# A change to a kernel

A Trainium2 kernel in raw Bass. Each change is traced through the code before it is run; then its result is given, and at the end why.

## The inputs

From the reference program:

~~~python
kernel_name = 'mk_adaln_ffn_d1_seqx_r8_0ed05b'
~~~

The reference program's inputs, by name, type and shape:

~~~text
x: float32 [2, 512, 128]
cond_512: float32 [2, 64]
L0_cond_down_project: float32 [128, 32]
L0_cond_down_gamma: float32 [64, 32]
L0_cond_down_beta: float32 [64, 32]
L0_cond_up_project: float32 [32, 128]
L0_cond_up_gamma: float32 [64, 128]
L0_cond_up_beta: float32 [64, 128]
L0_ffn_gate_W: float32 [8, 128]
L0_ffn_w1_e: float32 [8, 128, 512]
L0_ffn_w3_e: float32 [8, 128, 512]
L0_ffn_w2_e: float32 [8, 512, 128]
L0_ffn_w1_s: float32 [8, 128, 64]
L0_ffn_w3_s: float32 [8, 128, 64]
L0_ffn_w2_s: float32 [8, 64, 128]
~~~

## The kernel

This version passes the check below. Parts that the changes do not touch are left out, as marked.

~~~python
from contextlib import ExitStack
import concourse.bass as bass
from concourse import mybir
F32 = mybir.dt.float32
F32R = mybir.dt.float32r
BF16 = mybir.dt.bfloat16
I32 = mybir.dt.int32
U32 = mybir.dt.uint32
ALU = mybir.AluOpType
ACT = mybir.ActivationFunctionType
AX = mybir.AxisListType.X
P = 128
TOPK = 2
RING = 4
AHEAD = 3
RAW = 3
LO_ON_VECTOR = (0, 3, 6)
def build(nc, x, x_cols, params, w13, w2, out):
    B, S, D = x.shape
    T = B * S
    TT = T // P
    TB = S // P
    E = w13.shape[1] - 1
    F = w13.shape[2] // 2
    FC = F // P
    H = 32
    C = 64
    SHARED = E
    UNITS = B * FC
    NT = TOPK * TT + E - 1
    NTP = NT + NT % 2
    PAIRS = TOPK * TT
    ALPHA = 0.5
    GATE_SHARED = ALPHA / E
    MODS = 2 * H + 2 * D
    AT_MODS, AT_COND, AT_DOWN, AT_UP = 0, MODS, MODS + B, MODS + B + H
    AT_GATE = AT_UP + D
    assert D == P and S == F == 512 and UNITS == 8 and NT == 23 and AT_GATE + E == params.shape[1]
    with ExitStack() as ctx:
        def sb(name, shape, dt=F32):
            return ctx.enter_context(nc.sbuf_tensor(name, shape, dt))
        def psum(name, shape, dt=F32):
            return ctx.enter_context(nc.psum_tensor(name, shape, dt))
        def sem(name):
            return ctx.enter_context(nc.semaphore(name))
        x2_rows = nc.dram_tensor("x2_rows", [T, 2 * D], F32R, kind="Internal").ap()
        sum_b = nc.dram_tensor("sum_b", [T + P, D], F32, kind="Internal").ap()
        sums = [out, sum_b]
        raw = sb("raw", [P, RAW, 3 * F])
        w13_hi = sb("w13_hi", [P, E + 1, 2 * F], F32R)
        w13_lo = sb("w13_lo", [P, E + 1, 2 * F], F32R)
        w2_parts = sb("w2_parts", [P, E + 1, FC, 2, D], F32R)
        pr = sb("pr", [P, params.shape[1]])
        xT = sb("xT", [P, T])
        x_tok = sb("x_tok", [P, TT, D])
        cond_wide = sb("cond_wide", [C, B, P])
        w_down = sb("w_down", [P, B, H])
        w_up = sb("w_up", [H, B, D])
        small = sb("small", [P, T])
        inner = small[0:H]
        yT = small[:, 0:S]
        x2T = sb("x2T", [P, T])
# ... lines 63 to 67 left out
        zeros = sb("zeros", [P, D])
        warm = sb("warm", [P, 512], BF16)
        desc = sb("desc", [P, E])
        thresholds = sb("thresholds", [P, TT])
# ... lines 72 to 75 left out
        before = sb("before", [P, P], BF16)
        ones = sb("ones", [P, P], BF16)
        top = sb("top", [P, TOPK, TT])
        below = sb("below", [P, TOPK, TT, E])
# ... lines 80 to 84 left out
        exps = sb("exps", [P, TT, E])
# ... lines 86 to 112 left out
        hh = sb("hh", [P, 2, F], F32R)
        hl = sb("hl", [P, 2, F], F32R)
        y_main = small[:, S:S + 2 * D].rearrange("p (s d) -> p s d", s=2)
        y = small[:, S + 2 * D:S + 4 * D].rearrange("p (s d) -> p s d", s=2)
        shared_rows = xT[:].rearrange("p (j d) -> p j d", d=D)
        gu = psum("gu", [P, 4, 512])
        hT = psum("hT", [P, 2, 512])
        px = psum("px", [P, 512])
        py = psum("py", [P, 512])
        params_in, x_in, rows_in = sem("params_in"), sem("x_in"), sem("rows_in")
        raw_in = [sem(f"raw_in{r}") for r in range(RAW)]
        raw_free = [sem(f"raw_free{r}") for r in range(RAW)]
        consts, consts_step, warm_ready = sem("consts"), sem("consts_step"), sem("warm_ready")
        hi_done = sem("hi_done")
        lo_vector, lo_pool = sem("lo_vector"), sem("lo_pool")
# ... lines 128 to 133 left out
        logits_done, below_done, second_done, exps_done = (
            sem("logits_done"), sem("below_done"), sem("second_done"), sem("exps_done"))
# ... lines 136 to 138 left out
        g_done, u_done, silu_done, h_done = sem("g_done"), sem("u_done"), sem("silu_done"), sem("h_done")
        hh_done, hl_done = sem("hh_done"), sem("hl_done")
        yT_done, yT_copied, y_turned, shared_done = (
            sem("yT_done"), sem("yT_copied"), sem("y_turned"), sem("shared_done"))
# ... lines 143 to 147 left out
        block = ctx.enter_context(nc.Block())
        def expert_at(n):
            return SHARED if n == 0 else n - 1
        def tile_loop(eng, first, last, step):
            rounds = (last - first + 1) // RING
            with eng.Fori(0, rounds) as i:
                for k in range(RING):
                    step(RING * i + (first + k), i + (first + k) // RING, (first + k) % RING)
            for t in range(first + RING * rounds, last + 1):
                step(t, t // RING, t % RING)
        @block.sync
        def _(sp):
            sp.dma_start(pr[:], params).then_inc(params_in, 16)
            sp.dma_start(xT[:], x_cols).then_inc(x_in, 16)
            for n in range(E + 1):
                if n >= RAW:
                    sp.wait_ge(raw_free[n % RAW], n // RAW)
                sp.dma_start(raw[:, n % RAW, 0:2 * F], w13[:, expert_at(n)]).then_inc(raw_in[n % RAW], 16)
                sp.dma_start(raw[:, n % RAW, 2 * F:3 * F], w2[:, expert_at(n)]).then_inc(raw_in[n % RAW], 16)
                if n == 2:
                    sp.dma_start(x_tok[:], x.rearrange("b (j p) d -> p (b j) d", p=P)).then_inc(rows_in, 16)
                    sp.wait_ge(consts, 1)
                    sp.dma_start(out[T:T + P], zeros[:]).then_inc(zeros_set, 16)
                    sp.dma_start(sum_b.rearrange("(a p) d -> p a d", p=P),
                                 zeros[:].unsqueeze(1).to_broadcast([P, TT + 1, D])).then_inc(zeros_set, 16)
                if n in (STORE_AFTER, STORE_AFTER + 1):
                    b = n - STORE_AFTER
                    sp.wait_ge(rows_done, b + 1)
                    sp.dma_start(x2_rows.rearrange("(j p) d -> p j d", p=P)[:, TB * b:TB * b + TB].bitcast(F32),
                                 x2_parts[:, TB * b:TB * b + TB].rearrange("p j k d -> p j (k d)").bitcast(F32)
                                 ).then_inc(x2_stored, 16)
            for b in range(B):
                sp.wait_ge(shared_done, b + 1)
                sp.dma_start(out[S * b:S * b + S].rearrange("(j p) d -> p j d", p=P),
                             shared_rows[:, TB * b:TB * b + TB]).then_inc(sums_set, 16)
            sp.wait_ge(sums_set, 16 * B)
            sp.wait_ge(zeros_set, 16 * 2)
            sp.wait_ge(x2_stored, 16 * B)
        @block.gpsimd
        def _(pool):
            nc.gpsimd.memset(warm[:], 0.0).then_inc(warm_ready, 1)
            nc.gpsimd.memset(ident[:], 0.0).then_inc(consts_step, 1)
            nc.gpsimd.memset(before[:], 0.0).then_inc(consts_step, 1)
            nc.gpsimd.memset(ones[:], 1.0).then_inc(consts_step, 1)
            pool.wait_ge(consts_step, 3)
            nc.gpsimd.affine_select(out=ident[:], in_=ident[:], compare_op=ALU.not_equal, fill=1.0,
                                    base=0, pattern=[[-1, P]], channel_multiplier=1).then_inc(consts_step, 1)
            nc.gpsimd.affine_select(out=before[:], in_=before[:], compare_op=ALU.is_ge, fill=1.0,
                                    base=0, pattern=[[-1, P]], channel_multiplier=1).then_inc(consts_step, 1)
            pool.wait_ge(consts_step, 5)
            nc.gpsimd.tensor_copy(ident_r[:], ident[:]).then_inc(consts_step, 1)
            for ap, pattern, start, per_partition in (
                (desc[:], [[-1, E]], E, 0),
# ... lines 201 to 205 left out
            ):
                nc.gpsimd.iota(ap, pattern=pattern, base=start, channel_multiplier=per_partition,
                               allow_small_or_imprecise_dtypes=True).then_inc(consts_step, 1)
            pool.wait_ge(consts_step, 12)
            nc.gpsimd.memset(zeros[:], 0.0).then_inc(consts, 1)
            for n in range(E + 1):
                if n not in LO_ON_VECTOR:
                    e, r = expert_at(n), n % RAW
                    pool.wait_ge(hi_done, n + 1)
                    nc.gpsimd.tensor_tensor(w13_lo[:, e], raw[:, r, 0:2 * F], w13_hi[:, e].bitcast(F32),
                                            ALU.subtract).then_inc(lo_pool, 1)
                    nc.gpsimd.tensor_tensor(
                        w2_parts[:, e, :, 1], raw[:, r, 2 * F:3 * F].rearrange("p (c d) -> p c d", c=FC),
                        w2_parts[:, e, :, 0].bitcast(F32), ALU.subtract).then_inc(lo_pool, 1)
                    pool.wait_ge(lo_pool, 2 * sum(m not in LO_ON_VECTOR for m in range(n + 1)))
                    nc.gpsimd.sem_inc(raw_free[r], 1)
            def gather(t):
                if t >= RING:
                    pool.wait_ge(xT_done, t - RING + 1)
                nc.gpsimd.indirect_dma_start(
                    out=xg[:, t % RING], out_offset=None, in_=x2_rows,
                    in_offset=bass.IndirectOffsetOnAxis(ap=src_idx[:, t:t + 1], axis=0),
                ).then_inc(gathered[t % RING], 16)
            def scatter_add(t):
                pool.wait_ge(y_out, t + 1)
                if t >= 2:
                    pool.wait_ge(scattered[t % 2], 16 * (t // 2))
                nc.gpsimd.indirect_dma_start(
                    out=sums[t % 2], out_offset=bass.IndirectOffsetOnAxis(ap=dst_idx[:, t:t + 1], axis=0),
                    in_=y[:, t % 2], in_offset=None, compute_op=ALU.add,
                ).then_inc(scattered[t % 2], 16)
            pool.wait_ge(x2_stored, 16 * B)
            pool.wait_ge(src_ready, 1)
            for t in range(RING):
                gather(t)
            pool.wait_ge(dst_ready, 1)
            pool.wait_ge(zeros_set, 16 * 2)
            pool.wait_ge(sums_set, 16 * B)
            for t in range(RING, RING + AHEAD):
                gather(t)
            for t in range(NT):
                if t + RING + AHEAD < NT:
                    gather(t + RING + AHEAD)
                scatter_add(t)
            pool.wait_ge(scattered[0], 16 * ((NT + 1) // 2))
            pool.wait_ge(scattered[1], 16 * (NT // 2))
            pool.dma_start(out[0:T], sum_b[0:T], accum_op=ALU.add,
                           max_dma_last_dim=8192).then_inc(merged, 16)
            pool.wait_ge(merged, 16)
        @block.scalar
        def _(act):
            def weights_hi(n):
                e, r = expert_at(n), n % RAW
                act.wait_ge(raw_in[r], 32 * (n // RAW + 1))
                nc.scalar.activation(w13_hi[:, e], raw[:, r, 0:2 * F], ACT.Copy)
                nc.scalar.activation(w2_parts[:, e, :, 0], raw[:, r, 2 * F:3 * F].rearrange(
                    "p (c d) -> p c d", c=FC), ACT.Copy).then_inc(hi_done, 1)
            def silu_g(n, s):
                act.wait_ge(g_done, n + 1)
                nc.scalar.activation(silu[:, s], gu[:, s], ACT.Silu).then_inc(silu_done, 1)
            def rows_out(b):
                act.wait_ge(rows_turned, b + 1)
                nc.scalar.activation(x2_parts[:, TB * b:TB * b + TB].rearrange("p j k d -> p (j k d)"),
                                     hT[:].rearrange("p k c -> p (k c)"), ACT.Copy).then_inc(rows_done, 1)
            def unit_hi(u):
                act.wait_ge(h_done, u + 1)
                nc.scalar.activation(hh[:, u % 2], h[:, u % 2], ACT.Copy).then_inc(hh_done, 1)
            def yT_out(b):
                act.wait_ge(yT_done, b + 1)
                if b:
                    act.wait_ge(y_turned, b)
                nc.scalar.activation(yT, hT[:, 0], ACT.Copy).then_inc(yT_copied, 1)
            weights_hi(0)
            for b in range(B):
                act.wait_ge(inner_done, b + 1)
                nc.scalar.activation(inner[:, S * b:S * b + S], gu[0:H, 2 + b], ACT.Relu).then_inc(relu_done, 1)
            for b in range(B):
                act.wait_ge(x2_done, b + 1)
                nc.scalar.activation(x2h[:, S * b:S * b + S], x2T[:, S * b:S * b + S], ACT.Copy).then_inc(x2h_done, 1)
            act.wait_ge(below_done, 1)
            nc.scalar.activation(exps[:], below[:, 0], ACT.Exp).then_inc(exps_done, 1)
            weights_hi(1)
            rows_out(0)
            act.wait_ge(second_done, 1)
            nc.scalar.activation(exp_second[:], top[:, 1], ACT.Exp).then_inc(exps_done, 1)
            silu_g(0, 0)
            rows_out(1)
            weights_hi(2)
            for u in range(1, UNITS):
                unit_hi(u - 1)
                silu_g(u, u % 2)
                if u == FC + 1:
                    yT_out(0)
                if u + 2 <= E:
                    weights_hi(u + 2)
            def split_x(t, s):
                act.wait_ge(xT_done, t + 1)
                nc.scalar.activation(xs[:, s].rearrange("p k q -> p (k q)"), px[:, 0:2 * P],
                                     ACT.Copy).then_inc(xs_done, 1)
            def split_h(t, s):
                act.wait_ge(hT_done, t + 1)
                nc.scalar.activation(hh[:, s], hT[:, s], ACT.Copy).then_inc(hh_done, 1)
            def y_first(t, s):
                act.wait_ge(y_done, t + 1)
                nc.scalar.activation(y_main[:, s], py[:, 0:D], ACT.Copy).then_inc(y_main_done, 1)
            split_x(0, 0)
            unit_hi(UNITS - 1)
            silu_g(UNITS, 0)
            split_x(1, 1)
            yT_out(1)
            def step(t, turn, r):
                s = r % 2
                silu_g(UNITS + t, s)
                split_x(t + 1, 1 - s)
                split_h(t - 1, 1 - s)
                if not isinstance(t, int) or t >= 2:
                    y_first(t - 2, s)
            step(1, 0, 1)
            step(2, 0, 2)
            tile_loop(act, 3, NT - 2, step)
            silu_g(UNITS + NT - 1, (NT - 1) % 2)
            split_h(NT - 2, (NT - 2) % 2)
            y_first(NT - 3, (NT - 3) % 2)
# ... lines 329 to 332 left out
        def _(dve):
            tt, ts, stt = nc.vector.tensor_tensor, nc.vector.tensor_scalar, nc.vector.scalar_tensor_tensor
            reduce = nc.vector.tensor_reduce
            steps = [0]
            def step_on(ins, wait=True):
                steps[0] += 1
                ins.then_inc(step_done, 1)
                if wait:
                    dve.wait_ge(step_done, steps[0])
            def wide(a):
                return a.unsqueeze(2).to_broadcast([P, TT, E])
            def weights_lo(n):
                e, r = expert_at(n), n % RAW
                dve.wait_ge(hi_done, n + 1)
                tt(w13_lo[:, e], raw[:, r, 0:2 * F], w13_hi[:, e].bitcast(F32), ALU.subtract).then_inc(lo_vector, 1)
                tt(w2_parts[:, e, :, 1], raw[:, r, 2 * F:3 * F].rearrange("p (c d) -> p c d", c=FC),
                   w2_parts[:, e, :, 0].bitcast(F32), ALU.subtract).then_inc(raw_free[r], 1)
            def unit_mix(u):
                dve.wait_ge(u_done, u + 1)
                dve.wait_ge(silu_done, u + 1)
                stt(h[:, u % 2], silu[:, u % 2], GATE_SHARED, gu[:, 2 + u % 2], ALU.mult, ALU.mult).then_inc(h_done, 1)
            def unit_lo(u):
                dve.wait_ge(hh_done, u + 1)
                tt(hl[:, u % 2], h[:, u % 2], hh[:, u % 2].bitcast(F32), ALU.subtract).then_inc(hl_done, 1)
            def shared_out(b):
                dve.wait_ge(y_turned, b + 1)
                tt(shared_rows[:, TB * b:TB * b + TB], py[:].rearrange("p (j d) -> p j d", j=TB),
                   x_tok[:, TB * b:TB * b + TB], ALU.add).then_inc(shared_done, 1)
            dve.wait_ge(params_in, 16)
            nc.vector.tensor_copy(cond_wide[:], pr[0:C, AT_COND:AT_COND + B].unsqueeze(2).to_broadcast([C, B, P])
                                  ).then_inc(cond_ready, 1)
            dve.wait_ge(mods_done, 1)
            tt(w_down[:], gu[:, 0:2, 0:H], pr[:, AT_DOWN:AT_DOWN + H].unsqueeze(1).to_broadcast([P, B, H]),
               ALU.mult).then_inc(scaled, 1)
            tt(w_up[:], gu[0:H, 0:2, 2 * H:2 * H + D], pr[0:H, AT_UP:AT_UP + D].unsqueeze(1).to_broadcast([H, B, D]),
               ALU.mult).then_inc(scaled, 1)
            dve.wait_ge(scaled, 1)
            tt(w_down[:], w_down[:], gu[:, 0:2, H:2 * H], ALU.add).then_inc(down_ready, 1)
            dve.wait_ge(scaled, 2)
            tt(w_up[:], w_up[:], gu[0:H, 0:2, 2 * H + D:2 * H + 2 * D], ALU.add).then_inc(up_ready, 1)
            step_on(nc.vector.memset(base[:], 0.0), wait=False)
            weights_lo(0)
            dve.wait_ge(x_in, 16)
            for b in range(B):
                dve.wait_ge(adapted, b + 1)
                tt(x2T[:, S * b:S * b + S], hT[:, b], xT[:, S * b:S * b + S], ALU.add).then_inc(x2_done, 1)
            for b in range(B):
                dve.wait_ge(x2h_done, b + 1)
                tt(x2l[:, S * b:S * b + S], x2T[:, S * b:S * b + S], x2h[:, S * b:S * b + S].bitcast(F32),
                   ALU.subtract).then_inc(x2l_done, 1)
            dve.wait_ge(consts, 1)
            desc_w = desc[:].unsqueeze(1).to_broadcast([P, TT, E])
            def pick(k, logits, signal):
                step_on(reduce(top[:, k], logits, AX, ALU.max))
                tt(below[:, k], logits, wide(top[:, k]), ALU.subtract).then_inc(signal, 1)
                dve.wait_ge(signal, 1)
                step_on(stt(cand[:], below[:, k], 0.0, desc_w, ALU.is_equal, ALU.mult))
                step_on(reduce(best[:], cand[:], AX, ALU.max))
                step_on(tt(chosen[:, k], cand[:], wide(best[:]), ALU.is_equal))
            dve.wait_ge(logits_done, 1)
            pick(0, px[:, 0:TT * E].rearrange("p (j e) -> p j e", e=E), below_done)
            step_on(stt(left[:], chosen[:, 0], -1e30, below[:, 0], ALU.mult, ALU.add))
            pick(1, left[:], second_done)
            tt(sel[:], chosen[:, 0], chosen[:, 1], ALU.add).then_inc(sel_done, 1)
            unit_mix(0)
            dve.wait_ge(exps_done, 1)
            step_on(reduce(total[:], exps[:], AX, ALU.add))
            step_on(nc.vector.reciprocal(gates[:, 0], total[:]))
            dve.wait_ge(exps_done, 2)
            step_on(tt(gates[:, 1], gates[:, 0], exp_second[:], ALU.mult))
            step_on(ts(gates[:], gates[:], 1.0 - ALPHA, None, ALU.mult))
            unit_lo(0)
            dve.wait_ge(places_done, 1)
            step_on(tt(filled[:], px[:, TT * E:TT * E + E].unsqueeze(2).to_broadcast([P, E, TT]),
                       thresholds[:].unsqueeze(1).to_broadcast([P, E, TT]), ALU.is_gt))
# ... lines 408 to 415 left out
            step_on(nc.vector.tensor_copy(pos[:], pos_f[:]))
            step_on(ts(in_tile[:], pos[:], P - 1, None, ALU.bitwise_and), wait=False)
            step_on(ts(tile_at[:], pos[:], P.bit_length() - 1, None, ALU.logical_shift_right))
            unit_lo(1)
            step_on(tt(hot_tile[:], tile_at[:].unsqueeze(2).to_broadcast([P, PAIRS, NTP]),
                       tile_iota[:].unsqueeze(1).to_broadcast([P, PAIRS, NTP]), ALU.is_equal), wait=False)
            for k in range(TOPK):
# ... lines 423 to 426 left out
            unit_mix(2)
            step_on(tt(spread[:], hot_tile[:].unsqueeze(2).to_broadcast([P, PAIRS, 3, NTP]),
                       payload[:].bitcast(F32).unsqueeze(3).to_broadcast([P, PAIRS, 3, NTP]), ALU.mult), wait=False)
            unit_lo(2)
            for k in range(TOPK):
                tt(hot_slot[:, TT * k:TT * k + TT], in_tile[:, TT * k:TT * k + TT].unsqueeze(2).to_broadcast([P, TT, P]),
                   slot_iota[:].unsqueeze(1).to_broadcast([P, TT, P]), ALU.is_equal).then_inc(hot_done, 1)
# ... lines 434 to 436 left out
                       base[:, 3, 4:].unsqueeze(1).to_broadcast([P, NTP, E]), ALU.is_ge))
            step_on(reduce(expert_of[:], passed[:], AX, ALU.add))
            ts(tile_expert[:], expert_of[:], float(E - 1), None, ALU.min).then_inc(experts_ready, 1)
            unit_lo(3)
            weights_lo(LO_ON_VECTOR[1])
            unit_mix(4)
            dve.wait_ge(dispatched, 1)
            step_on(nc.vector.tensor_copy(slot_info[:], px[:, 0:3 * NTP].rearrange("p (c t) -> p c t", c=3)))
            ts(src_idx[:], slot_info[:, 0], -1.0, 0.0, ALU.add, ALU.max).then_inc(src_ready, 1)
            step_on(tt(slot_gate[:], slot_info[:, 1], slot_info[:, 2], ALU.add), wait=False)
            step_on(ts(empty[:], slot_info[:, 0], 0.0, dump_row[:, 0:1], ALU.is_equal, ALU.mult))
            stt(dst_idx[:], slot_info[:, 0], -1.0, empty[:], ALU.add, ALU.add).then_inc(dst_ready, 1)
            dve.wait_ge(rows_in, 16)
            for u in range(5, UNITS):
                unit_lo(u - 1)
                unit_mix(u)
                if u == FC + 1:
                    shared_out(0)
                if u == FC + 1:
                    weights_lo(LO_ON_VECTOR[2])
            def mix(t, s):
                dve.wait_ge(u_done, UNITS + t + 1)
                dve.wait_ge(silu_done, UNITS + t + 1)
                stt(h[:, s], silu[:, s], slot_gate[:, bass.ds(t, 1)], gu[:, 2 + s], ALU.mult,
                    ALU.mult).then_inc(h_done, 1)
            def split_h(t, s):
                dve.wait_ge(hh_done, UNITS + t + 1)
                tt(hl[:, s], hT[:, s], hh[:, s].bitcast(F32), ALU.subtract).then_inc(hl_done, 1)
            def y_rows(t, s, sent):
                dve.wait_ge(y_main_done, t + 1)
                if sent is not None:
                    dve.wait_ge(scattered[s], 16 * sent)
                tt(y[:, s], y_main[:, s], py[:, D:2 * D], ALU.add).then_inc(y_out, 1)
            unit_lo(UNITS - 1)
            mix(0, 0)
            mix(1, 1)
            shared_out(1)
            split_h(0, 0)
            for t in (2, 3):
                mix(t, t % 2)
                split_h(t - 1, (t - 1) % 2)
                y_rows(t - 2, t % 2, None)
            def step(t, turn, r):
                s = r % 2
                mix(t, s)
                split_h(t - 1, 1 - s)
                y_rows(t - 2, s, RING // 2 * turn + r // 2 - 1)
            tile_loop(dve, 4, NT - 1, step)
            split_h(NT - 1, (NT - 1) % 2)
            for t in (NT - 2, NT - 1):
                y_rows(t, t % 2, t // 2)
        @block.tensor
        def _(pe):
# ... lines 490 to 496 left out
            i.then_inc(mods_done, 1)
            pe.wait_ge(x_in, 16)
            pe.wait_ge(down_ready, 1)
            for b in range(B):
                mm(gu[0:H, 2 + b], w_down[:, b], xT[:, S * b:S * b + S], start=True, stop=True).then_inc(inner_done, 1)
            pe.wait_ge(up_ready, 1)
            for b in range(B):
# ... lines 504 to 510 left out
            def unit1(u):
                b, c, s = u // FC, u % FC, u % 2
                pe.wait_ge(x2l_done, b + 1)
                if u >= 2:
                    pe.wait_ge(h_done, u - 1)
                tokens = slice(S * b, S * b + S)
                for part, done in ((0, g_done), (1, u_done)):
                    cols = slice(F * part + P * c, F * part + P * c + P)
                    acc = gu[:, 2 * part + s]
                    mm(acc, w13_hi[:, SHARED, cols], x2h[:, tokens], start=True, stop=False)
                    mm(acc, w13_hi[:, SHARED, cols], x2l[:, tokens], start=False, stop=False)
                    mm(acc, w13_lo[:, SHARED, cols], x2h[:, tokens], start=False, stop=True).then_inc(done, 1)
            def unit2(u):
                b, c, s = u // FC, u % FC, u % 2
                pe.wait_ge(hl_done, u + 1)
                if u == FC:
                    pe.wait_ge(yT_copied, 1)
                hi, lo = w2_parts[:, SHARED, c, 0], w2_parts[:, SHARED, c, 1]
                mm(hT[:, 0], hi, hh[:, s], start=(c == 0), stop=False)
                mm(hT[:, 0], lo, hh[:, s], start=False, stop=False)
                i = mm(hT[:, 0], hi, hl[:, s], start=False, stop=(c == FC - 1))
                if c == FC - 1:
                    i.then_inc(yT_done, 1)
            def turn_y(b):
                pe.wait_ge(yT_copied, b + 1)
                for j in range(TB):
                    i = nc.tensor.transpose(py[:, P * j:P * j + P], yT[:, P * j:P * j + P], ident[:])
                i.then_inc(y_turned, 1)
            def turn_rows(b):
                pe.wait_ge(x2l_done, b + 1)
                if b:
                    pe.wait_ge(rows_done, b)
                for j in range(TB):
                    for k, part in enumerate((x2h, x2l)):
                        i = nc.tensor.transpose(
                            hT[:, j // 2, 256 * (j % 2) + P * k:256 * (j % 2) + P * k + P].bitcast(F32R),
                            part[:, S * b + P * j:S * b + P * j + P], ident_r[:])
                i.then_inc(rows_turned, 1)
            pe.wait_ge(consts, 1)
            pe.wait_ge(lo_vector, 1)
            pe.wait_ge(raw_free[0], 1)
            turn_rows(0)
            unit1(0)
            turn_rows(1)
# ... lines 555 to 583 left out
            def transpose_x(t, turn, r):
                pe.wait_ge(gathered[r], 16 * (turn + 1))
                for k in range(2):
                    i = nc.tensor.transpose(px[:, P * k:P * k + P].bitcast(F32R), xg[:, r, P * k:P * k + P], ident_r[:])
                i.then_inc(xT_done, 1)
            expert = [pe.alloc_register(f"expert{r}") for r in range(RING)]
            def load_expert(t, r):
                pe.reg_load(expert[r], tile_expert[0:1, bass.ds(t, 1)])
            def layer1(t, r, load=True):
                e, s = pe.snap(expert[r], min_val=0, max_val=E), r % 2
                pe.wait_ge(xs_done, t + 1)
                for part, done in ((0, g_done), (1, u_done)):
                    if part and load:
                        load_expert(t + 1, (r + 1) % RING)
                    acc = gu[:, 2 * part + s]
                    cols = slice(part * F, part * F + F)
                    mm(acc, xs[:, s, 0], w13_hi[:, bass.ds(e, 1), cols], start=True, stop=False)
                    mm(acc, xs[:, s, 0], w13_lo[:, bass.ds(e, 1), cols], start=False, stop=False)
                    mm(acc, xs[:, s, 1], w13_hi[:, bass.ds(e, 1), cols], start=False, stop=True).then_inc(done, 1)
            def transpose_h(t, s):
                pe.wait_ge(h_done, UNITS + t + 1)
                for c in range(FC):
                    i = nc.tensor.transpose(hT[:, s, P * c:P * c + P], h[:, s, P * c:P * c + P], ident[:])
                i.then_inc(hT_done, 1)
            def layer2(t, r, first=False):
                e, s = pe.snap(expert[r], min_val=0, max_val=E), r % 2
                pe.wait_ge(hl_done, UNITS + t + 1)
                if first:
                    pe.wait_ge(shared_done, B)
                else:
                    pe.wait_ge(y_out, t)
                for c in range(FC):
                    f = slice(P * c, P * c + P)
                    mm(py[:, 0:2 * D], hh[:, s, f],
                       w2_parts[:, bass.ds(e, 1), c].rearrange("p e k d -> p (e k d)"), start=(c == 0), stop=False)
                    i = mm(py[:, 0:D], hl[:, s, f],
                           w2_parts[:, bass.ds(e, 1), c, 0].rearrange("p e d -> p (e d)"),
                           start=False, stop=(c == FC - 1))
                i.then_inc(y_done, 1)
            pe.wait_ge(src_ready, 1)
            transpose_x(0, 0, 0)
            pe.wait_ge(experts_ready, 1)
            load_expert(0, 0)
            pe.wait_ge(lo_pool, 2 * (E + 1 - len(LO_ON_VECTOR)))
            pe.wait_ge(lo_vector, len(LO_ON_VECTOR))
            pe.wait_ge(raw_free[0], 3)
            pe.wait_ge(h_done, UNITS - 1)
            layer1(0, 0)
            unit2(7)
            transpose_x(1, 0, 1)
            pe.wait_ge(h_done, UNITS)
            layer1(1, 1)
            turn_y(1)
            transpose_x(2, 0, 2)
            transpose_h(0, 0)
            layer1(2, 2)
            transpose_x(3, 0, 3)
            transpose_h(1, 1)
            layer2(0, 0, first=True)
            def step(t, turn, r):
                s = r % 2
                layer1(t, r)
                nxt = (r + 1) % RING
                transpose_x(t + 1, turn + (r + 1) // RING, nxt)
                transpose_h(t - 1, 1 - s)
                layer2(t - 2, (r + 2) % RING)
            tile_loop(pe, 3, NT - 2, step)
            layer1(NT - 1, (NT - 1) % RING, load=False)
            transpose_h(NT - 2, (NT - 2) % 2)
            layer2(NT - 3, (NT - 3) % RING)
            transpose_h(NT - 1, (NT - 1) % 2)
            layer2(NT - 2, (NT - 2) % RING)
            layer2(NT - 1, (NT - 1) % RING)
WARM = 12
STORE_AFTER = 3
def kernel(**inputs):
    import numpy as np
    import concourse.bacc as bacc
    from concourse.bass_utils import run_bass_kernel_spmd
    given = {k: np.asarray(v) for k, v in inputs.items()}
    x = given["x"]
    B, S, D = x.shape
    E, _, F = given["L0_ffn_w1_e"].shape
    w1_s, w3_s, w2_s = (given["L0_ffn_" + n] for n in ("w1_s", "w3_s", "w2_s"))
    w1 = np.concatenate([given["L0_ffn_w1_e"].transpose(1, 0, 2), w1_s.transpose(1, 0, 2).reshape(D, 1, F)], axis=1)
    w3 = np.concatenate([given["L0_ffn_w3_e"].transpose(1, 0, 2), w3_s.transpose(1, 0, 2).reshape(D, 1, F)], axis=1)
    w2 = np.concatenate([given["L0_ffn_w2_e"], w2_s.reshape(1, F, D)], axis=0)
    small = [np.concatenate([given["L0_cond_" + n] for n in ("down_gamma", "down_beta", "up_gamma", "up_beta")], axis=1),
             given["cond_512"].T, given["L0_cond_down_project"], given["L0_cond_up_project"], given["L0_ffn_gate_W"].T]
    params = np.concatenate([np.pad(a, ((0, 128 - a.shape[0]), (0, 0))) for a in small], axis=1)
    laid = {
        "x": x,
        "x_cols": x.reshape(B * S, D).T,
        "params": params,
        "w13": np.concatenate([w1, w3], axis=2),
        "w2": w2.reshape(E + 1, F // 128, 128, D).transpose(2, 0, 1, 3).reshape(128, E + 1, F // 128 * D),
    }
    nc = bacc.Bacc("TRN2", target_bir_lowering=False, num_devices=1)
    arrays, args = {}, []
    for name, a in laid.items():
        a = np.ascontiguousarray(a)
        arrays["in_" + name] = a
        args.append(nc.dram_tensor("in_" + name, a.shape, mybir.dt.from_np(a.dtype), kind="ExternalInput").ap())
    args.append(nc.dram_tensor("out_0", (B * S + 128, D), F32, kind="ExternalOutput").ap())
    build(nc, *args)
    result = run_bass_kernel_spmd(nc, [arrays], core_ids=[0]).results[0]["out_0"]
    return result[:B * S].reshape(B, S, D)
~~~

## The check

Each version is built for the chip and then run in the instruction-level simulator with its race detector on. The run must end, and the outputs must be finite and agree with the reference within bounds. A version can fail by a data race, a semaphore race, a deadlock, NaN or inf, wrong values, a read of memory that it has not written, or a refusal by the build. The simulator fills memory that was never written with NaN and refuses most reads of bytes that still belong to an earlier tile. The race detector takes semaphore waits and drains, with what follows from them, as order. Queue order serves between TensorE's matmuls and transposes, except in the row-tile case below; on another engine it does not order a compute instruction's write after an earlier compute instruction's read, whatever the distance. It also counts as data races, when nothing orders them, two engines on one PSUM bank and 32-partition quadrant, reads included; two matmuls from different row tiles of one tiling mode into one bank and quadrant; and two Pool instructions in which different Q7 cores both read or both write the same 16 partitions, the cores being counted from each operand's start partition. A wait on an engine's compute instruction covers its earlier compute instructions. Most reads of SBUF or PSUM bytes last written under another tensor's name are refused, padding included.

## Change 1, to the kernel above

~~~diff
--- before.py
+++ after.py
@@ -14,10 +14,9 @@
 RING = 4
 AHEAD = 3
 RAW = 3
-LO_ON_VECTOR = (0, 3, 6)
-def build(nc, x, x_cols, params, w13, w2, out):
-    B, S, D = x.shape
-    T = B * S
+def build(nc, x_cols, params, w13, w2, out, B):
+    D, T = x_cols.shape
+    S = T // B
     TT = T // P
     TB = S // P
     E = w13.shape[1] - 1
@@ -52,7 +51,6 @@
         w2_parts = sb("w2_parts", [P, E + 1, FC, 2, D], F32R)
         pr = sb("pr", [P, params.shape[1]])
         xT = sb("xT", [P, T])
-        x_tok = sb("x_tok", [P, TT, D])
         cond_wide = sb("cond_wide", [C, B, P])
         w_down = sb("w_down", [P, B, H])
         w_up = sb("w_up", [H, B, D])
@@ -114,14 +112,13 @@
         hl = sb("hl", [P, 2, F], F32R)
         y_main = small[:, S:S + 2 * D].rearrange("p (s d) -> p s d", s=2)
         y = small[:, S + 2 * D:S + 4 * D].rearrange("p (s d) -> p s d", s=2)
-        shared_rows = xT[:].rearrange("p (j d) -> p j d", d=D)
+        shared_rows = x2T[:].rearrange("p (j d) -> p j d", d=D)
         gu = psum("gu", [P, 4, 512])
         hT = psum("hT", [P, 2, 512])
         px = psum("px", [P, 512])
         py = psum("py", [P, 512])
-        params_in, x_in, rows_in = sem("params_in"), sem("x_in"), sem("rows_in")
+        params_in, x_in = sem("params_in"), sem("x_in")
         raw_in = [sem(f"raw_in{r}") for r in range(RAW)]
-        raw_free = [sem(f"raw_free{r}") for r in range(RAW)]
         consts, consts_step, warm_ready = sem("consts"), sem("consts_step"), sem("warm_ready")
         hi_done = sem("hi_done")
         lo_vector, lo_pool = sem("lo_vector"), sem("lo_pool")
@@ -148,6 +145,14 @@
         block = ctx.enter_context(nc.Block())
         def expert_at(n):
             return SHARED if n == 0 else n - 1
+        def lo_count(n):
+            if n == 0:
+                return lo_vector, 2
+            if n < LO_VECTOR_FROM:
+                return lo_pool, 2 * n
+            return lo_vector, 2 * (n - LO_VECTOR_FROM + 2)
+        def w2_raw(r):
+            return raw[:, r, 2 * F:3 * F].rearrange("p (c d) -> p c d", c=FC)
         def tile_loop(eng, first, last, step):
             rounds = (last - first + 1) // RING
             with eng.Fori(0, rounds) as i:
@@ -160,12 +165,13 @@
             sp.dma_start(pr[:], params).then_inc(params_in, 16)
             sp.dma_start(xT[:], x_cols).then_inc(x_in, 16)
             for n in range(E + 1):
+                e, r = expert_at(n), n % RAW
                 if n >= RAW:
-                    sp.wait_ge(raw_free[n % RAW], n // RAW)
-                sp.dma_start(raw[:, n % RAW, 0:2 * F], w13[:, expert_at(n)]).then_inc(raw_in[n % RAW], 16)
-                sp.dma_start(raw[:, n % RAW, 2 * F:3 * F], w2[:, expert_at(n)]).then_inc(raw_in[n % RAW], 16)
+                    split_by, count = lo_count(n - RAW)
+                    sp.wait_ge(split_by, count)
+                sp.dma_start(raw[:, r, 0:2 * F], w13[:, e]).then_inc(raw_in[r], 16)
+                sp.dma_start(raw[:, r, 2 * F:3 * F], w2[:, e]).then_inc(raw_in[r], 16)
                 if n == 2:
-                    sp.dma_start(x_tok[:], x.rearrange("b (j p) d -> p (b j) d", p=P)).then_inc(rows_in, 16)
                     sp.wait_ge(consts, 1)
                     sp.dma_start(out[T:T + P], zeros[:]).then_inc(zeros_set, 16)
                     sp.dma_start(sum_b.rearrange("(a p) d -> p a d", p=P),
@@ -207,18 +213,31 @@
                 nc.gpsimd.iota(ap, pattern=pattern, base=start, channel_multiplier=per_partition,
                                allow_small_or_imprecise_dtypes=True).then_inc(consts_step, 1)
             pool.wait_ge(consts_step, 12)
-            nc.gpsimd.memset(zeros[:], 0.0).then_inc(consts, 1)
-            for n in range(E + 1):
-                if n not in LO_ON_VECTOR:
-                    e, r = expert_at(n), n % RAW
-                    pool.wait_ge(hi_done, n + 1)
+            nc.gpsimd.memset(thresholds[:, 0:1], -1.0).then_inc(consts_step, 1)
+            nc.gpsimd.memset(zeros[:], 0.0).then_inc(consts_step, 1)
+            pool.wait_ge(consts_step, 14)
+            nc.gpsimd.memset(warm[:, 0:2], 0.0).then_inc(consts, 1)
+            def weights_lo(n, part):
+                e, r = expert_at(n), n % RAW
+                pool.wait_ge(hi_done, n + 1)
+                if part == 0:
                     nc.gpsimd.tensor_tensor(w13_lo[:, e], raw[:, r, 0:2 * F], w13_hi[:, e].bitcast(F32),
                                             ALU.subtract).then_inc(lo_pool, 1)
-                    nc.gpsimd.tensor_tensor(
-                        w2_parts[:, e, :, 1], raw[:, r, 2 * F:3 * F].rearrange("p (c d) -> p c d", c=FC),
-                        w2_parts[:, e, :, 0].bitcast(F32), ALU.subtract).then_inc(lo_pool, 1)
-                    pool.wait_ge(lo_pool, 2 * sum(m not in LO_ON_VECTOR for m in range(n + 1)))
-                    nc.gpsimd.sem_inc(raw_free[r], 1)
+                else:
+                    nc.gpsimd.tensor_tensor(w2_parts[:, e, :, 1], w2_raw(r), w2_parts[:, e, :, 0].bitcast(F32),
+                                            ALU.subtract).then_inc(lo_pool, 1)
+            def unit_lo(u):
+                pool.wait_ge(hh_done, u + 1)
+                nc.gpsimd.tensor_tensor(hl[:, u % 2], h[:, u % 2], hh[:, u % 2].bitcast(F32),
+                                        ALU.subtract).then_inc(hl_done, 1)
+            weights_lo(1, 0)
+            weights_lo(1, 1)
+            unit_lo(0)
+            weights_lo(2, 0)
+            unit_lo(1)
+            weights_lo(2, 1)
+            for u in range(2, UNITS):
+                unit_lo(u)
             def gather(t):
                 if t >= RING:
                     pool.wait_ge(xT_done, t - RING + 1)
@@ -258,8 +277,7 @@
                 e, r = expert_at(n), n % RAW
                 act.wait_ge(raw_in[r], 32 * (n // RAW + 1))
                 nc.scalar.activation(w13_hi[:, e], raw[:, r, 0:2 * F], ACT.Copy)
-                nc.scalar.activation(w2_parts[:, e, :, 0], raw[:, r, 2 * F:3 * F].rearrange(
-                    "p (c d) -> p c d", c=FC), ACT.Copy).then_inc(hi_done, 1)
+                nc.scalar.activation(w2_parts[:, e, :, 0], w2_raw(r), ACT.Copy).then_inc(hi_done, 1)
             def silu_g(n, s):
                 act.wait_ge(g_done, n + 1)
                 nc.scalar.activation(silu[:, s], gu[:, s], ACT.Silu).then_inc(silu_done, 1)
@@ -270,11 +288,10 @@
             def unit_hi(u):
                 act.wait_ge(h_done, u + 1)
                 nc.scalar.activation(hh[:, u % 2], h[:, u % 2], ACT.Copy).then_inc(hh_done, 1)
-            def yT_out(b):
-                act.wait_ge(yT_done, b + 1)
-                if b:
-                    act.wait_ge(y_turned, b)
-                nc.scalar.activation(yT, hT[:, 0], ACT.Copy).then_inc(yT_copied, 1)
+            def shared_out(b):
+                act.wait_ge(y_turned, b + 1)
+                nc.scalar.activation(shared_rows[:, TB * b:TB * b + TB].rearrange("p j d -> p (j d)"), py[:],
+                                     ACT.Copy).then_inc(shared_done, 1)
             weights_hi(0)
             for b in range(B):
                 act.wait_ge(inner_done, b + 1)
@@ -282,22 +299,20 @@
             for b in range(B):
                 act.wait_ge(x2_done, b + 1)
                 nc.scalar.activation(x2h[:, S * b:S * b + S], x2T[:, S * b:S * b + S], ACT.Copy).then_inc(x2h_done, 1)
-            act.wait_ge(below_done, 1)
-            nc.scalar.activation(exps[:], below[:, 0], ACT.Exp).then_inc(exps_done, 1)
             weights_hi(1)
             rows_out(0)
             act.wait_ge(second_done, 1)
+            nc.scalar.activation(exps[:], below[:, 0], ACT.Exp).then_inc(exps_done, 1)
             nc.scalar.activation(exp_second[:], top[:, 1], ACT.Exp).then_inc(exps_done, 1)
             silu_g(0, 0)
             rows_out(1)
-            weights_hi(2)
             for u in range(1, UNITS):
                 unit_hi(u - 1)
                 silu_g(u, u % 2)
+                if u % 2:
+                    weights_hi(2 + u // 2)
                 if u == FC + 1:
-                    yT_out(0)
-                if u + 2 <= E:
-                    weights_hi(u + 2)
+                    shared_out(0)
             def split_x(t, s):
                 act.wait_ge(xT_done, t + 1)
                 nc.scalar.activation(xs[:, s].rearrange("p k q -> p (k q)"), px[:, 0:2 * P],
@@ -310,19 +325,21 @@
                 nc.scalar.activation(y_main[:, s], py[:, 0:D], ACT.Copy).then_inc(y_main_done, 1)
             split_x(0, 0)
             unit_hi(UNITS - 1)
-            silu_g(UNITS, 0)
-            split_x(1, 1)
-            yT_out(1)
             def step(t, turn, r):
                 s = r % 2
                 silu_g(UNITS + t, s)
                 split_x(t + 1, 1 - s)
-                split_h(t - 1, 1 - s)
+                if not isinstance(t, int) or t >= 1:
+                    split_h(t - 1, 1 - s)
                 if not isinstance(t, int) or t >= 2:
                     y_first(t - 2, s)
-            step(1, 0, 1)
-            step(2, 0, 2)
-            tile_loop(act, 3, NT - 2, step)
+            for t in range(LOOP_FROM):
+                step(t, t // RING, t % RING)
+                if t == 0:
+                    shared_out(1)
+                if 1 <= t <= 3:
+                    weights_hi(5 + t)
+            tile_loop(act, LOOP_FROM, NT - 2, step)
             silu_g(UNITS + NT - 1, (NT - 1) % 2)
             split_h(NT - 2, (NT - 2) % 2)
             y_first(NT - 3, (NT - 3) % 2)
@@ -345,19 +362,17 @@
                 e, r = expert_at(n), n % RAW
                 dve.wait_ge(hi_done, n + 1)
                 tt(w13_lo[:, e], raw[:, r, 0:2 * F], w13_hi[:, e].bitcast(F32), ALU.subtract).then_inc(lo_vector, 1)
-                tt(w2_parts[:, e, :, 1], raw[:, r, 2 * F:3 * F].rearrange("p (c d) -> p c d", c=FC),
-                   w2_parts[:, e, :, 0].bitcast(F32), ALU.subtract).then_inc(raw_free[r], 1)
+                tt(w2_parts[:, e, :, 1], w2_raw(r), w2_parts[:, e, :, 0].bitcast(F32),
+                   ALU.subtract).then_inc(lo_vector, 1)
             def unit_mix(u):
                 dve.wait_ge(u_done, u + 1)
                 dve.wait_ge(silu_done, u + 1)
                 stt(h[:, u % 2], silu[:, u % 2], GATE_SHARED, gu[:, 2 + u % 2], ALU.mult, ALU.mult).then_inc(h_done, 1)
-            def unit_lo(u):
-                dve.wait_ge(hh_done, u + 1)
-                tt(hl[:, u % 2], h[:, u % 2], hh[:, u % 2].bitcast(F32), ALU.subtract).then_inc(hl_done, 1)
-            def shared_out(b):
-                dve.wait_ge(y_turned, b + 1)
-                tt(shared_rows[:, TB * b:TB * b + TB], py[:].rearrange("p (j d) -> p j d", j=TB),
-                   x_tok[:, TB * b:TB * b + TB], ALU.add).then_inc(shared_done, 1)
+            def yT_out(b):
+                dve.wait_ge(yT_done, b + 1)
+                if b:
+                    dve.wait_ge(y_turned, b)
+                tt(yT, hT[:, 0], xT[:, S * b:S * b + S], ALU.add).then_inc(yT_copied, 1)
             dve.wait_ge(params_in, 16)
             nc.vector.tensor_copy(cond_wide[:], pr[0:C, AT_COND:AT_COND + B].unsqueeze(2).to_broadcast([C, B, P])
                                   ).then_inc(cond_ready, 1)
@@ -401,7 +416,6 @@
             dve.wait_ge(exps_done, 2)
             step_on(tt(gates[:, 1], gates[:, 0], exp_second[:], ALU.mult))
             step_on(ts(gates[:], gates[:], 1.0 - ALPHA, None, ALU.mult))
-            unit_lo(0)
             dve.wait_ge(places_done, 1)
             step_on(tt(filled[:], px[:, TT * E:TT * E + E].unsqueeze(2).to_broadcast([P, E, TT]),
                        thresholds[:].unsqueeze(1).to_broadcast([P, E, TT]), ALU.is_gt))
@@ -416,7 +430,6 @@
             step_on(nc.vector.tensor_copy(pos[:], pos_f[:]))
             step_on(ts(in_tile[:], pos[:], P - 1, None, ALU.bitwise_and), wait=False)
             step_on(ts(tile_at[:], pos[:], P.bit_length() - 1, None, ALU.logical_shift_right))
-            unit_lo(1)
             step_on(tt(hot_tile[:], tile_at[:].unsqueeze(2).to_broadcast([P, PAIRS, NTP]),
                        tile_iota[:].unsqueeze(1).to_broadcast([P, PAIRS, NTP]), ALU.is_equal), wait=False)
             for k in range(TOPK):
@@ -427,7 +440,6 @@
             unit_mix(2)
             step_on(tt(spread[:], hot_tile[:].unsqueeze(2).to_broadcast([P, PAIRS, 3, NTP]),
                        payload[:].bitcast(F32).unsqueeze(3).to_broadcast([P, PAIRS, 3, NTP]), ALU.mult), wait=False)
-            unit_lo(2)
             for k in range(TOPK):
                 tt(hot_slot[:, TT * k:TT * k + TT], in_tile[:, TT * k:TT * k + TT].unsqueeze(2).to_broadcast([P, TT, P]),
                    slot_iota[:].unsqueeze(1).to_broadcast([P, TT, P]), ALU.is_equal).then_inc(hot_done, 1)
@@ -437,8 +449,6 @@
                        base[:, 3, 4:].unsqueeze(1).to_broadcast([P, NTP, E]), ALU.is_ge))
             step_on(reduce(expert_of[:], passed[:], AX, ALU.add))
             ts(tile_expert[:], expert_of[:], float(E - 1), None, ALU.min).then_inc(experts_ready, 1)
-            unit_lo(3)
-            weights_lo(LO_ON_VECTOR[1])
             unit_mix(4)
             dve.wait_ge(dispatched, 1)
             step_on(nc.vector.tensor_copy(slot_info[:], px[:, 0:3 * NTP].rearrange("p (c t) -> p c t", c=3)))
@@ -446,14 +456,10 @@
             step_on(tt(slot_gate[:], slot_info[:, 1], slot_info[:, 2], ALU.add), wait=False)
             step_on(ts(empty[:], slot_info[:, 0], 0.0, dump_row[:, 0:1], ALU.is_equal, ALU.mult))
             stt(dst_idx[:], slot_info[:, 0], -1.0, empty[:], ALU.add, ALU.add).then_inc(dst_ready, 1)
-            dve.wait_ge(rows_in, 16)
             for u in range(5, UNITS):
-                unit_lo(u - 1)
                 unit_mix(u)
                 if u == FC + 1:
-                    shared_out(0)
-                if u == FC + 1:
-                    weights_lo(LO_ON_VECTOR[2])
+                    yT_out(0)
             def mix(t, s):
                 dve.wait_ge(u_done, UNITS + t + 1)
                 dve.wait_ge(silu_done, UNITS + t + 1)
@@ -467,21 +473,24 @@
                 if sent is not None:
                     dve.wait_ge(scattered[s], 16 * sent)
                 tt(y[:, s], y_main[:, s], py[:, D:2 * D], ALU.add).then_inc(y_out, 1)
-            unit_lo(UNITS - 1)
-            mix(0, 0)
-            mix(1, 1)
-            shared_out(1)
-            split_h(0, 0)
-            for t in (2, 3):
-                mix(t, t % 2)
-                split_h(t - 1, (t - 1) % 2)
-                y_rows(t - 2, t % 2, None)
+            yT_out(1)
+            weights_lo(3)
+            weights_lo(4)
+            weights_lo(5)
             def step(t, turn, r):
                 s = r % 2
                 mix(t, s)
-                split_h(t - 1, 1 - s)
-                y_rows(t - 2, s, RING // 2 * turn + r // 2 - 1)
-            tile_loop(dve, 4, NT - 1, step)
+                if not isinstance(t, int) or t >= 1:
+                    split_h(t - 1, 1 - s)
+                if not isinstance(t, int) or t >= 4:
+                    y_rows(t - 2, s, RING // 2 * turn + r // 2 - 1)
+                elif t >= 2:
+                    y_rows(t - 2, s, None)
+            for t in range(LOOP_FROM):
+                step(t, t // RING, t % RING)
+                if 2 <= t <= 4:
+                    weights_lo(4 + t)
+            tile_loop(dve, LOOP_FROM, NT - 1, step)
             split_h(NT - 1, (NT - 1) % 2)
             for t in (NT - 2, NT - 1):
                 y_rows(t, t % 2, t // 2)
@@ -547,8 +556,7 @@
                             part[:, S * b + P * j:S * b + P * j + P], ident_r[:])
                 i.then_inc(rows_turned, 1)
             pe.wait_ge(consts, 1)
-            pe.wait_ge(lo_vector, 1)
-            pe.wait_ge(raw_free[0], 1)
+            pe.wait_ge(lo_vector, 2)
             turn_rows(0)
             unit1(0)
             turn_rows(1)
@@ -620,34 +628,28 @@
                            w2_parts[:, bass.ds(e, 1), c, 0].rearrange("p e d -> p (e d)"),
                            start=False, stop=(c == FC - 1))
                 i.then_inc(y_done, 1)
+            def step(t, turn, r):
+                layer1(t, r)
+                if not isinstance(t, int) or t >= 1:
+                    transpose_x(t + 1, turn + (r + 1) // RING, (r + 1) % RING)
+                    transpose_h(t - 1, (r + 1) % 2)
+                if not isinstance(t, int) or t >= 2:
+                    layer2(t - 2, (r + 2) % RING, first=isinstance(t, int) and t == 2)
             pe.wait_ge(src_ready, 1)
             transpose_x(0, 0, 0)
             pe.wait_ge(experts_ready, 1)
             load_expert(0, 0)
-            pe.wait_ge(lo_pool, 2 * (E + 1 - len(LO_ON_VECTOR)))
-            pe.wait_ge(lo_vector, len(LO_ON_VECTOR))
-            pe.wait_ge(raw_free[0], 3)
-            pe.wait_ge(h_done, UNITS - 1)
-            layer1(0, 0)
-            unit2(7)
-            transpose_x(1, 0, 1)
             pe.wait_ge(h_done, UNITS)
-            layer1(1, 1)
-            turn_y(1)
-            transpose_x(2, 0, 2)
-            transpose_h(0, 0)
-            layer1(2, 2)
-            transpose_x(3, 0, 3)
-            transpose_h(1, 1)
-            layer2(0, 0, first=True)
-            def step(t, turn, r):
-                s = r % 2
-                layer1(t, r)
-                nxt = (r + 1) % RING
-                transpose_x(t + 1, turn + (r + 1) // RING, nxt)
-                transpose_h(t - 1, 1 - s)
-                layer2(t - 2, (r + 2) % RING)
-            tile_loop(pe, 3, NT - 2, step)
+            for t in range(LOOP_FROM):
+                split_by, count = lo_count(t + 1)
+                pe.wait_ge(split_by, count)
+                step(t, t // RING, t % RING)
+                if t == 0:
+                    unit2(UNITS - 1)
+                    transpose_x(1, 0, 1)
+                    turn_y(1)
+            pe.wait_ge(lo_vector, 2 * (E - LO_VECTOR_FROM + 2))
+            tile_loop(pe, LOOP_FROM, NT - 2, step)
             layer1(NT - 1, (NT - 1) % RING, load=False)
             transpose_h(NT - 2, (NT - 2) % 2)
             layer2(NT - 3, (NT - 3) % RING)
@@ -655,7 +657,9 @@
             layer2(NT - 2, (NT - 2) % RING)
             layer2(NT - 1, (NT - 1) % RING)
 WARM = 12
-STORE_AFTER = 3
+STORE_AFTER = 4
+LOOP_FROM = 6
+LO_VECTOR_FROM = 3
 def kernel(**inputs):
     import numpy as np
     import concourse.bacc as bacc
@@ -672,7 +676,6 @@
              given["cond_512"].T, given["L0_cond_down_project"], given["L0_cond_up_project"], given["L0_ffn_gate_W"].T]
     params = np.concatenate([np.pad(a, ((0, 128 - a.shape[0]), (0, 0))) for a in small], axis=1)
     laid = {
-        "x": x,
         "x_cols": x.reshape(B * S, D).T,
         "params": params,
         "w13": np.concatenate([w1, w3], axis=2),
@@ -685,6 +688,6 @@
         arrays["in_" + name] = a
         args.append(nc.dram_tensor("in_" + name, a.shape, mybir.dt.from_np(a.dtype), kind="ExternalInput").ap())
     args.append(nc.dram_tensor("out_0", (B * S + 128, D), F32, kind="ExternalOutput").ap())
-    build(nc, *args)
+    build(nc, *args, B)
     result = run_bass_kernel_spmd(nc, [arrays], core_ids=[0]).results[0]["out_0"]
     return result[:B * S].reshape(B, S, D)
~~~

### Trace

**Step 1. Hunks in order.**
- `LO_ON_VECTOR` goes. `build` takes `B` and drops `x`, and `S = T // B`.
- `x_tok` goes, along with `rows_in` and its wait.
- `shared_rows` now aliases `x2T` instead of `xT`.
- `raw_free` goes. `lo_count(n)` names `lo_vector` or `lo_pool` with a count.
- SP: reuse of `raw` waits on `lo_count(n - RAW)`.
- Pool: sets `thresholds[:, 0:1]` to -1. `consts` moves to a memset of `warm[:, 0:2]`. Low parts are made for n = 1, 2 only. `unit_lo(0..7)` arrives, all of it before the gathers.
- ACT: loses `yT_out` and gains `shared_out`. `exps` moves after `second_done`. `weights_hi` is spread out, and steps below `LOOP_FROM` are unrolled.
- DVE: loses `unit_lo` and gains `yT_out` with the residual from `xT`. It does `weights_lo` for 0 and 3..8.
- PE: early tiles wait per expert, with `unit2(7)` and `turn_y(1)` inside trip t = 0.
- Constants: `STORE_AFTER = 4`, `LOOP_FROM = 6`, `LO_VECTOR_FROM = 3`.

**Step 2. Shapes and counts.** `x_cols` is D by T, so D = 128. With B = 2 and S = 512, T = 1024 and TT = 8. NT = 23 gives E = 8, so n runs 0..8. Pool makes four `lo_pool` increments (n = 1, 2). DVE handles n = 0, 3, 4, 5, 6, 7, 8, which is 14 `lo_vector` increments. `lo_count(8)` is 2*(8-3+2) = 14, and the final PE wait `2 * (E - LO_VECTOR_FROM + 2)` is also 14. The counts agree.

**Step 3. Reuse of `raw`.** n = 3 waits `lo_vector` 2, n = 4 waits `lo_pool` 2, n = 5 waits `lo_pool` 4, n = 6 waits `lo_vector` 4, and n = 8 waits 8. Each subtraction also waited for `hi_done`, so ACT's read of the slot is covered. ACT calls `weights_hi` in the order 0, 1, 2 (u=1), 3 (u=3), 4 (u=5), 5 (u=7), 6, 7, 8 (t=1..3), which matches `hi_done >= n + 1`.

**Step 4. Can an early tile use an expert not yet split?** PE trip t waits `lo_count(t + 1)`, which is expert t. The threshold of -1 makes `ALU.is_gt` true for any count in column 0, which would give every expert at least one tile and make tile t's expert at most t. The lines turning `filled` into `base` are left out. The tile total stays at most 23: with k empty experts the bound is 23.94 + k/128, which is below 24.

**Step 5. `x2T` as `shared_rows`.** The printed readers of `x2T` are ACT's `x2h` copy and DVE's `x2l` subtraction. `shared_out(0)` waits `y_turned`, from a PE transpose that follows `unit1`, which waited `x2l_done`. Printed accesses are ordered.

**Step 6. `py` between `shared_out(0)` and `turn_y(1)`.** Could PE overwrite `py` while ACT reads it? `turn_y(1)` waits `yT_copied` 2 only, but PE earlier passes `pe.wait_ge(h_done, UNITS)`. That needs DVE `unit_mix(7)`, which waits `silu_done` 8, from `silu_g(7)`. On ACT that follows `shared_out(0)` at u = 5, and a wait on a compute instruction covers earlier compute ones on its engine. `layer2(0)` waits `shared_done` B. The bank is safe.

**Step 7. `yT_out` on DVE.** `tt(yT, hT[:, 0], xT[...], ALU.add)` has one PSUM input and one SBUF input, within the single PSUM tensor input that the Trainium skill's PSUM page allows VectorE. `xT` arrived under `x_in`. `unit2(4)` waits `yT_copied` 1, and `transpose_h(0, 0)` follows `turn_y(1)`, which waits 2. Bank `hT[:, 0]` is ordered.

**Step 8. Operands of Pool `unit_lo`.** `h`, `hh` and `hl` are SBUF tensors, so GPSIMD's bar on PSUM is not touched. `h` now has a Pool reader, and `unit_mix(u)` overwrites the slot of u - 2. The order would come through PE's `unit2(u-2)` before `unit1(u)`, in lines left out.

**Step 9. `memset(warm[:, 0:2], 0.0)`.** The buffer was announced by `warm_ready`. If PE's warm-up matmuls read these columns, this second Pool write waits for nothing on PE. The reading lines are left out, so this remains a possible race.

**Step 10. Does Pool reach its gathers?** `for u in range(2, UNITS): unit_lo(u)` stands before `def gather` and every gather call. Its last trip is `unit_lo(7)`, which executes `pool.wait_ge(hh_done, 8)`. Who gives the eighth increment? ACT's loop `for u in range(1, UNITS)` calls `unit_hi(u - 1)`, that is `unit_hi(0..6)`: seven increments. The eighth comes from `unit_hi(UNITS - 1)`, whose place on ACT is:

`split_x(0, 0)`
`unit_hi(UNITS - 1)`

So `split_x(0, 0)` must pass `act.wait_ge(xT_done, 1)` first.

**Step 11. Who raises `xT_done` to 1?** The printed increment is in `transpose_x`, and its first call is `transpose_x(0, 0, 0)`. That executes `pe.wait_ge(gathered[0], 16)`. The increment on `gathered[0]` is from `gather(0)` on Pool, in `for t in range(RING): gather(t)`, after `unit_lo(7)` in Pool's program. A Pool wait holds the later instructions of its own stream, so `gather(0)` is not issued.

The cycle: Pool waits for `hh_done` 8. ACT, at `split_x(0, 0)`, waits for `xT_done` 1. PE, at `transpose_x(0)`, waits for `gathered[0]` 16. Pool has to issue that gather. Could another `hh_done` increment arrive? `split_h` on ACT also increments it, but it comes later in the same ACT stream. In the old code the low parts were on DVE, so Pool reached the gathers without `hh_done`; moving `unit_lo` closed the loop.

**Step 12. Does anything upstream break the cycle?** Pool's `unit_lo(6)` needs `hh_done` 7, from `unit_hi(6)` at ACT u = 7, which is reachable. DVE `unit_mix(7)` can supply `h_done` 8, but ACT is not there to use it. DVE then sits in `yT_out(1)` awaiting `yT_done` 2, which needs `unit2(7)` on PE, behind `transpose_x(0)`. No engine can move.

**Step 13. Weighing.** The four-link wait cycle rests wholly on printed lines and holds on every schedule. The `warm` rewrite is a possible race whose reader is unseen, so it ranks below. The likely outcome is that the run stops with Pool, ACT and PE blocked, before the first gather.

Verdict before the run: it deadlocks (chance of passing: 3 in 100).

### Result

The version failed with a data race.

~~~text
RaceCondition: Single-core race (core 0)
WRITE(warm) without proper synchronization with prior op READ(warm) which is PE instruction #12, but this WRITE is only synchronized with PE instructions through #0.
Prior Instruction I-861 :  PE Matmult out=[dt.float32@py_set:[[512, 128], [1, 512]]] in=[dt.bfloat16@warm_set:[[512, 128], [1, 512]], dt.bfloat16@warm_set:[[512, 128], [1, 128]]] start_tensor_calc=True stop_tensor_calc=True tile_size=(128, 128) tile_position=(0, 0) 
Current Instruction I-117 :  PL Memset wait:S[consts_step]>=14 out=[dt.bfloat16@warm_set:[[512, 128], [1, 2]]] mode=Const constant=0  update:S[consts]++1
~~~

## Trying a fix

Step 9 found it: the WRITE is Pool's `memset(warm[:, 0:2], 0.0)`, held only by `consts_step` 14; the READ is PE's `Matmult`, instruction #12, against order through #0. Another carrier for `consts` is needed: `zeros`. Steps 10 and 11's deadlock needs `unit_lo(7)` after the first gathers.

~~~diff
--- before.py
+++ after.py
@@ -215,7 +215,6 @@
             pool.wait_ge(consts_step, 12)
             nc.gpsimd.memset(thresholds[:, 0:1], -1.0).then_inc(consts_step, 1)
-            nc.gpsimd.memset(zeros[:], 0.0).then_inc(consts_step, 1)
-            pool.wait_ge(consts_step, 14)
-            nc.gpsimd.memset(warm[:, 0:2], 0.0).then_inc(consts, 1)
+            pool.wait_ge(consts_step, 13)
+            nc.gpsimd.memset(zeros[:], 0.0).then_inc(consts, 1)
             def weights_lo(n, part):
                 e, r = expert_at(n), n % RAW
@@ -237,5 +236,5 @@
             unit_lo(1)
             weights_lo(2, 1)
-            for u in range(2, UNITS):
+            for u in range(2, UNITS - 1):
                 unit_lo(u)
             def gather(t):
@@ -258,4 +257,5 @@
             for t in range(RING):
                 gather(t)
+            unit_lo(UNITS - 1)
             pool.wait_ge(dst_ready, 1)
             pool.wait_ge(zeros_set, 16 * 2)
~~~

Pool no longer rewrites `warm`; `consts` follows 13 awaited steps and the `zeros` write itself. `gather(0)` now precedes the wait for `hh_done` 8, so `transpose_x(0, 0, 0)`, `split_x(0, 0)`, `unit_hi(7)` and then `unit_lo(7)` can proceed. SP's second `x2_stored` needs only `lo_pool` 4, already given. Left-out PE order and the thresholds remain the main risks; a pass is more likely than not. Chance of passing: 77 in 100.

The patched version passed the check.

The pass confirms the three hunks together; the patched version was not run on a chip. Removing the `warm` rewrite cures the race. No run tested the `unit_lo(7)` move alone; it gives up issuing that subtraction ahead of all gathers. The try's "needs" is too strong: by the printed lines, moving `unit_hi(UNITS - 1)` before `split_x(0, 0)` would break the cycle as well. The forecast's "needs only `lo_pool` 4" is false: the second `x2_stored` also waits for `rows_done` 2.

## Why change 1 failed

A write must be ordered after another engine's earlier read of the same bytes, by waits or drains or by what follows from them, and Pool's count of its own steps supplies none. Before the change, the printed lines wrote `warm` once, and the `zeros` memset that SP's stores need anyway carried `consts`.

Only the checker objects to this pair: both memsets store 0.0, so a matmul reads zeros before, during or after the second one.

The trace in hindsight. Step 9 found the right write, then stopped at "this remains a possible race". It treated the unseen reader as deciding. The printed side was enough for a firmer finding: every Pool wait before that memset is on `consts_step`, and `warm_ready` and `WARM = 12` suggest that another engine uses the buffer.

Step 13 was the false step: it ranked the cycle first because it holds on every schedule, and "the `warm` rewrite is a possible race whose reader is unseen, so it ranks below". It never asked which comes sooner. The memset stands in Pool's opening constants, ahead of `unit_lo(7)`, where the cycle starts.

The cycle of steps 10 and 11 follows from the printed lines. No run shows it, since the race was reported instead, and the patched version does not have it.

To carry over. When a write is added to a buffer already in use, as here to carry a semaphore, check that waits or drains, direct or through other instructions, order it after every other engine's earlier reads and writes of those bytes. Rank the faults found also by where each stands in the program: in this run the early race was reported and the later deadlock was not.
